# A change to a kernel

A Trainium2 kernel in raw Bass. Each change is traced through the code before it is run; then its result is given, and at the end why.

## The inputs

From the reference program:

~~~python
kernel_name = 'mk_gnn_preln_d1_gnn_r8_3d1fe4'
_drawn_inputs = setup_inputs
def setup_inputs(seed: int=0):
    np.random.seed(seed)
    _w = jnp.asarray
    def _rec_inputs():
        import jax
        import jax.numpy as jnp
        _gk = jax.random.key(seed)
        x = -0.0002117 + 1 * jax.random.normal(jax.random.fold_in(_gk, 1), (12500, 256), jnp.float32)
        src = jax.random.randint(jax.random.fold_in(_gk, 2), (200000,), 0, 12500, jnp.int32)
        dst = jax.random.randint(jax.random.fold_in(_gk, 3), (200000,), 0, 12500, jnp.int32)
        _o = jnp.argsort(dst, stable=True)
        src = src[_o]
        dst = dst[_o]
        return (x, src, dst)
    x, src, dst = _rec_inputs()
    def _L0_gnn_setup():
        import jax, jax.numpy as jnp
        import numpy as np
        N = 12500
        D = 256
        E = 37500
        BN_EPS = 1e-05
        def _batchnorm(x, gamma, beta):
            mean = jnp.mean(x, axis=0)
            var = jnp.var(x, axis=0)
            return (x - mean) * jax.lax.rsqrt(var + BN_EPS) * gamma + beta
        key = jax.random.key(seed)
        ks = jax.random.split(key, 8)
        h = jax.random.normal(ks[0], (N, D), dtype=jnp.float32)
        edge_index = jax.random.randint(ks[1], (2, E), 0, N, dtype=jnp.int64)
        W1 = jax.random.normal(ks[2], (D, 2 * D), dtype=jnp.float32) / np.sqrt(D)
        b1 = jnp.zeros((2 * D,), dtype=jnp.float32)
        g1 = jnp.ones((2 * D,), dtype=jnp.float32)
        bt1 = jnp.zeros((2 * D,), dtype=jnp.float32)
        W2 = jax.random.normal(ks[3], (2 * D, D), dtype=jnp.float32) / np.sqrt(2 * D)
        b2 = jnp.zeros((D,), dtype=jnp.float32)
        g2 = jnp.ones((D,), dtype=jnp.float32)
        bt2 = jnp.zeros((D,), dtype=jnp.float32)
        eps_gin = jnp.zeros((), dtype=jnp.float32)
        return {'h': h, 'edge_index': edge_index, 'W1': W1, 'b1': b1, 'g1': g1, 'bt1': bt1, 'W2': W2, 'b2': b2, 'g2': g2, 'bt2': bt2, 'eps_gin': eps_gin}
    _L0_gnn_all = _L0_gnn_setup()
    _L0_gnn_in = {k: v for k, v in _L0_gnn_all.items() if k in ('W1', 'b1', 'g1', 'bt1', 'W2', 'b2', 'g2', 'bt2', 'eps_gin')}
    del _L0_gnn_all
    return {'x': x, 'src': src, 'dst': dst, 'L0_gnn_W1': _L0_gnn_in['W1'], 'L0_gnn_b1': _L0_gnn_in['b1'], 'L0_gnn_g1': _L0_gnn_in['g1'], 'L0_gnn_bt1': _L0_gnn_in['bt1'], 'L0_gnn_W2': _L0_gnn_in['W2'], 'L0_gnn_b2': _L0_gnn_in['b2'], 'L0_gnn_g2': _L0_gnn_in['g2'], 'L0_gnn_bt2': _L0_gnn_in['bt2'], 'L0_gnn_eps_gin': _L0_gnn_in['eps_gin']}
def setup_inputs(seed=0):
    import zlib
    import numpy as np
    out = dict(_drawn_inputs(seed))
    spreads = {'L0_gnn_b1': (0.0, 0.8),
     'L0_gnn_g1': (1.0, 0.2),
     'L0_gnn_bt1': (0.0, 0.302),
     'L0_gnn_b2': (0.0, 0.8),
     'L0_gnn_g2': (1.0, 0.2),
     'L0_gnn_bt2': (0.0, 0.1)}
    factors = {}
    for name, (base, spread) in spreads.items():
        noise = np.random.default_rng([zlib.crc32(name.encode()), seed]).standard_normal(out[name].shape)
        drawn = base * np.exp(spread * noise) if base else spread * noise
        out[name] = jnp.asarray(drawn.astype(out[name].dtype))
    for name, factor in factors.items():
        out[name] = (out[name] * factor).astype(out[name].dtype)
    return out
~~~

## The kernel

This version passes the check below. Parts that the changes do not touch are left out, as marked.

~~~python
import concourse.bass as bass
from concourse import mybir
from contextlib import ExitStack
P = 128
D = 256
F = 512
DB, FB = D // P, F // P
GT = 8
PG = 2
SLOTS = GT * PG
RG = 4
W = 96
HALF = (W - 1) / 2
LN_EPS = BN_EPS = 1e-5
BANK = 512
Q = 4
QN = Q * P
TB = 3
XU = 8
XW = Q * D
X_FIRST = 4
X_EARLY = 16
SP_QUARTERS = 11
ACT_QUARTERS = 5
H_FROM = 30
H_NODES = 14
HB = 4
ROW_BUFS = 3
PIECE = 16
ROW_BYTES = 4 * D
def ceil(a, b):
    return -(-a // b)
def build(nc, x, src, dst, W1, b1, g1, bt1, W2, b2, g2, bt2, eps_gin, out):
    f32, i32 = mybir.dt.float32, mybir.dt.int32
    ALU = mybir.AluOpType
    ACT = mybir.ActivationFunctionType
    X = mybir.AxisListType.X
    N, E = x.shape[0], src.shape[0]
    NI = ceil(E, P * SLOTS)
    NT = ceil(N, P)
    assert NI == NT and NI >= 4 and N % 4 == 0 and NI * PG <= BANK
    LASTN = N - P * (NT - 1)
    NG, NE = NI * PG, NI * SLOTS
    TILES = ceil(E, P)
    assert ceil(TILES, GT) == NG
    EB = ceil(NE, P)
    FULLB = E // (P * P)
    RROWS = E // P - FULLB * P
    REDGE = E % P
    NZ = NT * P + W
    GW = max(w for w in range(1, BANK + 1) if N % w == 0)
    NW = N // GW
    NQF, NQ = N // QN, ceil(N, QN)
    TAILN = N - NQF * QN
    assert NT % Q == 2 and TAILN == P + LASTN
    ctx = ExitStack()
    with ctx:
        def sb(name, shape, dt=f32):
            return ctx.enter_context(nc.sbuf_tensor(name, shape, dt))
        def sem(name):
            return ctx.enter_context(nc.semaphore(name))
        at_dram = nc.dram_tensor("row_at", (EB, P, P), i32, kind="Internal").ap()
        x_bytes = x.rearrange("n d -> (n d)").bitcast(mybir.dt.uint8)
        h_dram = nc.dram_tensor("h_rows", (N, D), f32, kind="Internal").ap()
        h_bytes = h_dram.rearrange("n d -> (n d)").bitcast(mybir.dt.uint8)
        H_ACT = H_FROM - 1
        def quarters(q, n):
            return q * n // 4
# ... lines 69 to 75 left out
        SP_X = len(sp_groups)
# ... lines 77 to 87 left out
        t_dram = nc.dram_tensor("t_T", (NQ, P, FB, QN), f32, kind="Internal").ap()
# ... lines 89 to 91 left out
        WORK = 7 * XW
        ONCE = [n_early, n_w1, n_sel, n_tb, n_zt, D]
        MAIN = [WORK, sum(ONCE), 2 * EB * P + NE, 3 * GT * D]
        AHEAD2 = NQF - 1
        U_AT = X_EARLY * XW
        X_AFTER_T = (WORK + sum(ONCE[:3])) // XW
        TIN_AT = sum(MAIN[:3]) + GT * D
# ... lines 99 to 136 left out
        ident = sb("ident", [P, P])
# ... lines 138 to 182 left out
        ps = ctx.enter_context(nc.psum_tensor("ps", [P, 8, BANK], f32))
        win_ps = [ps[0:W, b, 0:D] for b in (0, 1)]
        winT_ps = ps[:, 2, 0:DB * W].rearrange("p (f w) -> p f w", w=W)
        hT_ps, hT_last = (a.rearrange("p (f n) -> p f n", n=P) for a in (ps[:, 3, 0:D], ps[:, 7, P:P + D]))
        t_ps = [ps[:, 4 + b, :] for b in range(TB)]
        tr_ps = [[ps[:, 2 + b, :] for b in (0, 1)], [ps[:, 4 + b, :] for b in (0, 1)]]
        misc_ps = ps[:, 6, :]
        base_ps = ps[:, 1, 0:NG]
        zero_ps = ps[:, 0, :].rearrange("p (f n) -> p f n", f=DB)
        prm_ps = ps[:, 5, P:P + 18]
        iota_ps = ps[:, 7, 0:W]
        flag_ps = ps[0:1, 5, 0:P]
        g_ps = ps[:, 0:2, :]
        c_ps = [[ps[:, 2 * b + f, :] for f in range(DB)] for b in (0, 1)]
        o_ps = [ps[:, 4 + 2 * b:6 + 2 * b, :] for b in (0, 1)]
        s_ident, s_iota, s_pad, s_zero, s_w = (sem(n) for n in ("s_ident", "s_iota", "s_pad", "s_zero", "s_w"))
        s_apart = sem("s_apart")
        s_first, s_firstf, s_firstT = sem("s_first"), sem("s_firstf"), sem("s_firstT")
        s_tab = [sem("s_tab_src"), sem("s_tab_dst")]
        s_prm, s_par = sem("s_prm"), sem("s_par")
        s_tabf, s_tr, s_trc = ([sem(f"{a}_{b}") for b in ("src", "dst")] for a in ("s_tabf", "s_tr", "s_trc"))
        s_base, s_pre, s_flagT, s_flag = sem("s_base"), sem("s_pre"), sem("s_flagT"), sem("s_flag")
        s_gd, s_gi, s_gr, s_gs, s_gh, s_gm, s_gp, s_gv, s_gq, s_gend = (
            sem(n) for n in ("s_gd", "s_gi", "s_gr", "s_gs", "s_gh", "s_gm", "s_gp", "s_gv", "s_gq", "s_gend"))
        s_idx0, s_idx = sem("s_idx0"), sem("s_idx")
        s_rows = [sem(f"s_rows{r}") for r in range(RG)]
        s_sprows = [sem(f"s_sprows{b}") for b in range(ROW_BUFS)]
        s_actrows = [sem(f"s_actrows{b}") for b in range(ROW_BUFS)]
        s_actat = [sem(f"s_actat{b}") for b in (0, 1)]
        s_spat = [sem(f"s_spat{b}") for b in (0, 1)]
        s_at, s_atd = sem("s_at"), sem("s_atd")
        s_pl = [sem(f"s_pl{b}") for b in range(HB)]
        s_hd = [sem(f"s_hd{b}") for b in range(HB)]
        s_pbn, s_pmv, s_psd, s_prs, s_pst, s_pn = (sem(n) for n in ("s_pbn", "s_pmv", "s_psd", "s_prs", "s_pst", "s_pn"))
        s_bn, s_mv, s_sd, s_rstd, s_st, s_h, s_sel, s_agg, s_add = (
            sem(n) for n in ("s_bn", "s_mv", "s_sd", "s_rstd", "s_st", "s_h", "s_sel", "s_agg", "s_add"))
        s_xt = [sem("s_xt_even"), sem("s_xt_odd")]
        s_ev, s_wT = sem("s_ev"), sem("s_wT")
        s_xbn, s_xmv, s_xsd, s_xrs, s_xst, s_hx, s_hT, s_hTc, s_zt, s_t, s_tb, s_tst, s_td = (
            sem(n) for n in ("s_xbn", "s_xmv", "s_xsd", "s_xrs", "s_xst", "s_hx", "s_hT", "s_hTc", "s_zt",
                             "s_t", "s_tb", "s_tst", "s_td"))
        s_td_full, s_td_tail = sem("s_td_full"), sem("s_td_tail")
        s_part1, s_part2 = sem("s_part1"), sem("s_part2")
        s_bn1, s_bn2, s_root1, s_root2 = sem("s_bn1"), sem("s_bn2"), sem("s_root1"), sem("s_root2")
        s_tin = [sem(f"s_tin{b}") for b in range(2)]
        s_u, s_c, s_y, s_yst = sem("s_u"), sem("s_c"), sem("s_y"), sem("s_yst")
        s_x = [sem(f"s_x{b}") for b in range(XU)]
        s_o = sem("s_o")
        s_rl, s_oT, s_sum = sem("s_rl"), sem("s_oT"), sem("s_sum")
        NTR = ceil(EB, 4)
        ZW = D
        ZV = 20 * ZW
        ZA = [ZV, ZV + NZ // 4, ZV + NZ * 5 // 12, NZ]
        def wait_apart(eng, s, value):
            eng.wait_ge(s, value)
            eng.sem_inc(s_apart, 1)
        def sp_tile(g, k):
            return g in sp_groups and k == GT - 1
        def act_tile(g, k):
            return g in act_groups and k == GT - 2
        def pool_tiles(g):
            return sum(not sp_tile(g, k) and not act_tile(g, k) for k in range(tiles_of(g)))
        def slot(g):
            return 4 if g % RG == 1 and g >= H_FROM else g % RG
        def rows_of(g, k):
            if sp_tile(g, k):
                return sp_rows[sp_groups.index(g) % ROW_BUFS]
            if act_tile(g, k):
                return act_rows[act_groups.index(g) % ROW_BUFS]
            return rows[slot(g)][:, k, :]
        def row_pieces(first, end, tiles):
            return [divmod(n, P // PIECE) for n in range(first, min(end, tiles * P // PIECE))]
        def batch_rows(b):
            return P if b < NQF else TAILN // 4
        def batch_parts(b):
            return row_parts(batch_rows(b))
        def batch_count(b):
            return 16 * sum(len(batch_parts(j)) for j in range(b % HB, b + 1, HB))
        def batch_nodes(a, b, first, end):
            return a[b * QN + 4 * first:b * QN + 4 * end, :].rearrange("(p j) d -> p j d", j=4)
        def wait_h(eng):
            for b in range(NQ - HB, NQ):
                wait_apart(eng, s_hd[b % HB], batch_count(b))
        def wait_rows(eng, g):
            eng.wait_ge(s_rows[g % RG], 16 * sum(pool_tiles(j) for j in range(g % RG, g + 1, RG)))
            if g in sp_groups:
                j = sp_groups.index(g)
                eng.wait_ge(s_sprows[j % ROW_BUFS], 16 * P * (j // ROW_BUFS + 1))
            if g in act_groups:
                j = act_groups.index(g)
                eng.wait_ge(s_actrows[j % ROW_BUFS], 16 * P * (j // ROW_BUFS + 1))
        def tiles_of(g):
            return min(GT, TILES - g * GT)
        TAB_LOADS = 16 * (bool(FULLB) + bool(RROWS) + bool(REDGE))
        def at_least(i, least):
            return not isinstance(i, int) or i >= least
        def over(eng, first, n, body):
            for i in range(min(first, n)):
                body(i)
            if n > first:
                with eng.Fori(first, n) as i:
                    body(i)
        def chunks(eng, un, n_full, body, tail):
            rounds = n_full // un
            def round_(r):
                for k in range(un):
                    body(r * un + k, k, r)
            if rounds:
                over(eng, 1, rounds, round_)
            for q in range(rounds * un, n_full):
                body(q, q % un, q // un)
            if TAILN:
                tail(n_full, n_full % un, n_full // un)
        def x_place(q, rows_=P):
            if q == NQ - 1:
                return x_tail[0:rows_, :, :]
            return arena[0:rows_, q * XW:(q + 1) * XW].rearrange("p (b n) -> p b n", b=2)
        def last_order(i):
            return (NQF, TAILN // 4) if i == 0 else (i - 1, P)
        def row_parts(rows_):
            return [(0, rows_)] if rows_ % 16 == 0 else [(0, rows_ // 16 * 16), (rows_ // 16 * 16, rows_)]
        def x_loaded(i):
            return 16 * sum(len(row_parts(last_order(j)[1])) for j in range(i % XU, i + 1, XU))
        block = ctx.enter_context(nc.Block())
        @block.sync
        def _(sp):
# ... lines 309 to 333 left out
            def load_node_tile(c, n=P):
# ... lines 335 to 343 left out
                a = x if c < H_NODES else h_dram
                sp.dma_start(xt[c % 2][0:n, :], a[bass.ds(c * P, n), :]).then_inc(s_xt[c % 2], 16)
            def store_t(q):
                sp.wait_ge(s_tb, FB * (q + 1))
                if q < NQF:
                    sp.dma_start(t_dram[q, :, :, :], tb[:, :, :]).then_inc(s_td if q < NQF - 1 else s_td_full, 16)
                else:
                    sp.dma_start(t_dram[q, :, :, 0:TAILN], tb_last[:, :, :]).then_inc(s_td_tail, 16)
            def load_x(i):
                k, r = i % XU, i // XU
                if r:
                    sp.wait_ge(s_x[k], x_loaded(i - XU))
                q, n = last_order(i)
                for a, b in row_parts(n):
                    sp.dma_start(x_place(i)[a:b, :, :],
                                 x[q * QN + 4 * a:q * QN + 4 * b, :].rearrange("(p b k) d -> p b (k d)", b=2, k=2)
                                 ).then_inc(s_x[k], 16)
            def load_at(j):
                b, p = divmod(sp_groups[j] * GT + GT - 1, P)
                sp.dma_start(sp_at[j % 2], at_dram[b, p:p + 1, :]).then_inc(s_spat[j % 2], 16)
# ... lines 364 to 383 left out
            def pieces_of_pass(c):
                if c < H_NODES:
                    return row_pieces(quarters(SP_QUARTERS, c), quarters(SP_QUARTERS, c + 1), SP_X)
                c -= H_NODES
                return [(SP_X + j, m) for j, m in row_pieces(quarters(SP_QUARTERS, c), quarters(SP_QUARTERS, c + 1),
                                                            len(sp_groups) - SP_X)]
            def load_t(q, k, r, n=QN):
                if at_least(q, 2):
                    sp.wait_ge(s_u, FB * (q - 1))
                sp.dma_start(tin[:, k % 2, :, 0:n],
                             t_dram[bass.ds(q, 1), :, :, 0:n].rearrange("c p f n -> p (c f) n")
                             ).then_inc(s_tin[k % 2], 16)
            T_AHEAD = 2
# ... lines 397 to 418 left out
            store_t(NQF - 1)
            sp.wait_ge(s_add, NG)
            for q in range(X_FIRST):
                load_x(q)
# ... lines 423 to 425 left out
            for q in range(NQF):
# ... lines 427 to 430 left out
                if X_FIRST + q == X_AFTER_T:
                    sp.wait_ge(s_td_full, 16)
                    sp.wait_ge(s_td_tail, 16)
                if X_FIRST + q < min(X_EARLY, NQF):
                    load_x(X_FIRST + q)
            sp.wait_ge(s_td_tail, 16)
            load_t(NQF, NQF, 0, TAILN)
            last = [NQ - 1 - (NQ - 1 - b) % 2 for b in (0, 1)]
            at_u = U_AT // XW
            in_1, in_0 = ceil(TIN_AT + FB * QN, XW), (U_AT + 2 * FB * QN) // XW
            for m, end, s, v in ((in_1, NQF, s_u, FB * (last[1] + 1)),
                                 (in_0, in_1, s_u, FB * (last[0] + 1)),
                                 (at_u + 2, in_0, s_c, last[1] + 1),
                                 (at_u, at_u + 2, s_c, last[0] + 1)):
                for i in range(m, end):
                    sp.wait_ge(s, v)
                    load_x(i)
            sp.wait_ge(s_rl, 2 * DB)
            load_x(NQ - 1)
        @block.gpsimd
        def _(pool):
            nc.gpsimd.memset(tab_i[0][:, EB - 1, :], 0).then_inc(s_pad, 1)
            nc.gpsimd.memset(tab_i[1][:, EB - 1, :], N).then_inc(s_pad, 1)
            nc.gpsimd.memset(ident[:, :], 0.0).then_inc(s_ident, 1)
            pool.wait_ge(s_ident, 1)
            nc.gpsimd.affine_select(out=ident[:, :], in_=ident[:, :], compare_op=ALU.not_equal, fill=1.0, base=0,
                                    pattern=[[-1, P]], channel_multiplier=1).then_inc(s_ident, 1)
            nc.gpsimd.iota(sched, pattern=[[P, NI], [0, PG]], base=-P,
                           channel_multiplier=0).then_inc(s_iota, 1)
            nc.gpsimd.iota(iota_w[:, :], pattern=[[1, W]], base=0, channel_multiplier=0,
                           allow_small_or_imprecise_dtypes=True).then_inc(s_iota, 1)
            def gather(g):
                if g == PG:
                    pool.wait_ge(s_trc[1], NTR)
                    wait_apart(pool, s_trc[0], NTR)
                    wait_apart(pool, s_atd, 16)
                if g >= RG:
                    wait_apart(pool, s_agg, g - RG + 1)
                if g == H_FROM:
                    wait_h(pool)
                for k in range(tiles_of(g)):
                    if sp_tile(g, k) or act_tile(g, k):
                        continue
                    t = g * GT + k
                    if t == 0:
                        wait_apart(pool, s_idx0, 16)
                    if t == 1:
                        wait_apart(pool, s_idx, 1)
                    at = idx[:, t:t + 1] if g < PG else src_i[:, t:t + 1]
                    nc.gpsimd.indirect_dma_start(
                        out=rows[slot(g)][:, k, :], out_offset=None, in_=(x if g < H_FROM else h_dram)[:, :],
                        in_offset=bass.IndirectOffsetOnAxis(ap=at, axis=0)).then_inc(s_rows[g % RG], 16)
            for g in range(RG):
                gather(g)
            pool.wait_ge(s_flag, 1)
            ok = pool.value_load(flag[0:1, 0:1], min_val=0, max_val=1)
            with pool.If(ok < 1):
                nc.gpsimd.iota(g_iota, pattern=[[1, GW]], base=0, channel_multiplier=0,
                               allow_small_or_imprecise_dtypes=True).then_inc(s_iota, 1)
                with pool.Fori(0, TILES) as t:
                    wait_apart(pool, s_gi, t + 1)
                    nc.gpsimd.indirect_dma_start(
                        out=g_row, out_offset=None, in_=x[:, :],
                        in_offset=bass.IndirectOffsetOnAxis(ap=g_idx, axis=0)).then_inc(s_gr, 16)
            for g in range(RG, NG):
                gather(g)
            def store_out(i):
                pool.wait_ge(s_sum, i + 1)
                q, n = last_order(i)
                for a, b in row_parts(n):
                    nc.gpsimd.dma_start(
                        out[q * QN + 4 * a:q * QN + 4 * b, :].rearrange("(p b k) d -> p b (k d)", b=2, k=2),
                        x_place(i)[a:b, :, :]).then_inc(s_o, 16)
            for i in range(NQ):
                store_out(i)
            pool.wait_ge(s_o, 16 * sum(len(row_parts(last_order(i)[1])) for i in range(NQ)))
        @block.vector
        def _(dve):
            V = nc.vector
            def partial_moments(rows_of, stats, s_stats):
                for r, o in zip(rows_of, stats):
                    last = V.bn_stats(o, r)
                last.then_inc(s_stats, 1)
            def moments(stats, mean_var, s_stats, s_mean, v):
                wait_apart(dve, s_stats, v)
                for o, m in zip(stats, mean_var):
                    last = V.bn_aggr(m, o)
                last.then_inc(s_mean, 1)
            def scale_and_shift(mean, std, shift, s_root, s_inv, s_done, v):
                dve.wait_ge(s_root, v)
                V.reciprocal(std, std).then_inc(s_inv, 1)
                dve.wait_ge(s_inv, v)
                V.scalar_tensor_tensor(shift, mean, -1.0, std, ALU.mult, ALU.mult).then_inc(s_done, 1)
            done = [0]
            def own(instruction):
                done[0] += 1
                instruction.then_inc(s_par, 1)
                dve.wait_ge(s_par, done[0])
            def zero(first, end):
                for n in range(first, end):
                    last = V.tensor_copy(aggT[:, :, n * ZW:(n + 1) * ZW], zero_ps)
                return last
            own(V.memset(row0, 0.0))
            own(V.memset(row0[0:1, :], 1.0))
            own(V.memset(ps[:, 0, :], 0.0))
            zero(0, 2)
            dve.wait_ge(s_first, 16)
# ... lines 538 to 543 left out
            for b in range(NTR):
                w = min(4, EB - 4 * b) * P
                dve.wait_ge(s_tr[1], b + 1)
                V.tensor_copy(dst_f[:, 4 * b * P:4 * b * P + w], tr_ps[1][b % 2][:, 0:w]).then_inc(s_trc[1], 1)
            def statistics(g):
                n = tiles_of(g)
                wait_rows(dve, g)
                partial_moments([rows_of(g, k) for k in range(n)], [st[:, g % 2, k, :] for k in range(n)],
                                s_bn)
            def mean_and_var(g):
                if g >= 2:
                    dve.wait_ge(s_h, g - 1)
                n = tiles_of(g)
                moments([st[:, g % 2, k, :] for k in range(n)], [mv[:, g % 2, k, :] for k in range(n)], s_bn, s_mv,
                        g + 1)
            def one_over(std, s_root, s_inv, v):
                dve.wait_ge(s_root, v)
                V.reciprocal(std, std).then_inc(s_inv, 1)
            def shift_of(mean, std, shift, s_inv, s_done, v):
                dve.wait_ge(s_inv, v)
                V.scalar_tensor_tensor(shift, mean, -1.0, std, ALU.mult, ALU.mult).then_inc(s_done, 1)
            def inverse(g):
                one_over(mv[:, g % 2, :, 1], s_sd, s_rstd, g + 1)
            def shift(g):
                shift_of(mv[:, g % 2, :, 0], mv[:, g % 2, :, 1], nb[:, g % 2, :], s_rstd, s_st, g + 1)
            def selection(g):
                if g >= 2:
                    dve.wait_ge(s_agg, g - 1)
                V.tensor_tensor(sel[:, g % 2, :, :],
                                rel[:, g * GT:(g + 1) * GT].unsqueeze(2).to_broadcast([P, GT, W]),
                                iota_ps.unsqueeze(1).to_broadcast([P, GT, W]), ALU.is_equal).then_inc(s_sel, 1)
            zero(8, 20).then_inc(s_zero, 1)
            statistics(0)
# ... lines 577 to 587 left out
            own(V.tensor_scalar(chk[:, 2:3], chk[:, 0:1], -1.0, 2 * HALF, ALU.mult, ALU.add))
            V.tensor_reduce(chk[:, 3:4], chk[:, 1:3], X, ALU.min).then_inc(s_pre, 1)
            statistics(1)
            dve.wait_ge(s_flagT, 2)
# ... lines 592 to 595 left out
            dve.wait_ge(s_par, done[0] + 2)
            V.tensor_copy(base_i[:, :], misc_ps[0:1, 0:NG]).then_inc(s_pre, 1)
            dve.wait_ge(s_flag, 1)
            ok = dve.value_load(flag[0:1, 0:1], min_val=0, max_val=1)
            dve.wait_ge(s_zero, 4)
            dve.wait_ge(s_pre, 2)
            with dve.If(ok < 1):
                dve.wait_ge(s_iota, 3)
                V.memset(g_nb, 0.0).then_inc(s_gd, 1)
                with dve.Fori(0, TILES) as t:
                    own = t * (4 + 2 * NW) + 1
                    dve.wait_ge(s_gd, own)
                    V.tensor_copy(g_idx, src_i[:, bass.ds(t, 1)]).then_inc(s_gi, 1)
                    V.tensor_copy(g_dst, dst_f[:, bass.ds(t, 1)]).then_inc(s_gd, 1)
                    dve.wait_ge(s_gr, 16 * t + 16)
                    V.bn_stats(g_stat, g_row).then_inc(s_gd, 1)
# ... lines 612 to 631 left out
            def add_window(w):
                at = dve.value_load(base_i[0:1, w:w + 1], min_val=0, max_val=NT * P)
                dve.wait_ge(s_wT, w + 1)
                if w >= 1:
                    dve.wait_ge(s_add, w)
                z = aggT[:, :, bass.ds(at, W)]
                V.tensor_tensor(z, z, winT_ps, ALU.add).then_inc(s_add, 1)
            def rows_of_node_tile(c):
                return P if c < NT - 1 else LASTN
            def statistics_node_tile(c):
                n = rows_of_node_tile(c)
                dve.wait_ge(s_xt[c % 2], 16 * (c // 2) + 16)
                partial_moments([xt[c % 2][0:n, :]], [xst[0:n, :]], s_xbn)
            def mean_and_var_node_tile(c):
                n = rows_of_node_tile(c)
                if c >= 1:
                    dve.wait_ge(s_hx, c)
                moments([xst[0:n, :]], [xmv[0:n, :]], s_xbn, s_xmv, c + 1)
            def inverse_node_tile(c):
                n = rows_of_node_tile(c)
                one_over(xmv[0:n, 1:2], s_xsd, s_xrs, c + 1)
            def shift_node_tile(c):
                n = rows_of_node_tile(c)
                shift_of(xmv[0:n, 0:1], xmv[0:n, 1:2], xnb[0:n, :], s_xrs, s_xst, c + 1)
            def z_tile(c):
                n, q, at = rows_of_node_tile(c), c // Q, c % Q * P
                dve.wait_ge(s_hT, c + 1)
                dve.wait_ge(s_add, min(PG * (c + 2), NG))
                if q >= 2 and c % Q == 0:
                    dve.wait_ge(s_t, FB * (q - 1))
                hT = hT_ps if c < NT - 1 else hT_last
                V.scalar_tensor_tensor(zt[q % 2][:, :, at:at + n], hT[:, :, 0:n], eps1[:, 0:1],
                                       aggT[:, :, c * P:c * P + n], ALU.mult, ALU.add).then_inc(s_zt, 1)
            def t_stats(q, m):
                dve.wait_ge(s_tb, FB * q + m + 1)
                t = tb if q < NQF else tb_last
                at = 3 + 6 * (q - NQF + 1)
                o = st1[:, m, q * 6:q * 6 + 6] if q < NQF - 1 else last1[:, m, at:at + 6]
                V.bn_stats(o, t[:, m, :]).then_inc(s_tst, 1)
            def statistics_batch(b):
                n = batch_rows(b)
                dve.wait_ge(s_pl[b % HB], batch_count(b))
                partial_moments([hb[b % HB][0:n, j, :] for j in range(4)], [pst[0:n, j, :] for j in range(4)], s_pbn)
            def mean_and_var_batch(b):
                n = batch_rows(b)
                if b >= 2:
                    dve.wait_ge(s_pn, b - 1)
                moments([pst[0:n, j, :] for j in range(4)], [pmv[0:n, b % 2, j, :] for j in range(4)], s_pbn, s_pmv,
                        b + 1)
            def inverse_batch(b):
                one_over(pmv[0:batch_rows(b), b % 2, :, 1], s_psd, s_prs, b + 1)
            def shift_batch(b):
                n = batch_rows(b)
                shift_of(pmv[0:n, b % 2, :, 0], pmv[0:n, b % 2, :, 1], pnb[0:n, b % 2, :], s_prs, s_pst, b + 1)
            def first_chunks_moments(last_, stats_, f, chunks_, s_part):
                V.bn_aggr(last_[:, f, 1:3], stats_[:, f, 0:chunks_ * 6]).then_inc(s_part, 1)
            def as_partial(last_, blocks, chunks_, s_part):
                dve.wait_ge(s_part, blocks + 1)
                V.tensor_scalar(last_[:, :, 2], last_[:, :, 2], float(chunks_ * QN), None, ALU.mult).then_inc(s_part, 1)
            def step(g):
                if 2 <= g < H_FROM:
                    statistics(g)
                if g % 2 == 0 and 0 <= (g - 4) // 2 < H_NODES:
                    statistics_node_tile((g - 4) // 2)
                if g <= H_FROM:
                    inverse(g - 1)
                if g % 2 == 1 and 0 <= (g - 5) // 2 < H_NODES:
                    inverse_node_tile((g - 5) // 2)
                if 0 <= g - 2 < NQ:
                    inverse_batch(g - 2)
                if g < H_FROM:
                    mean_and_var(g)
                if g % 2 == 0 and 0 <= (g - 4) // 2 < H_NODES:
                    mean_and_var_node_tile((g - 4) // 2)
                if g <= H_FROM:
                    shift(g - 1)
                if g % 2 == 1 and 0 <= (g - 5) // 2 < H_NODES:
                    shift_node_tile((g - 5) // 2)
                if 0 <= g - 2 < NQ:
                    shift_batch(g - 2)
                q, m = divmod(g - 2 * PG * Q, PG * Q)
                if q >= 0 and m < FB:
                    t_stats(q, m)
                if g >= 4:
                    add_window(g - 4)
                selection(g)
                if g % 2 == 1 and g >= 7:
                    z_tile((g - 7) // 2)
                if g - 1 < NQ:
                    statistics_batch(g - 1)
                    mean_and_var_batch(g - 1)
            for g in range(1, NG - 4):
                step(g)
            a, c, q = NG - 4, NT - 4, NQF - 2
            selection(a)
            add_window(a - 4)
            add_window(a - 3)
            z_tile(c - 1)
            t_stats(q, 0)
            selection(a + 1)
            add_window(a - 2)
            t_stats(q, 1)
            add_window(a - 1)
            z_tile(c)
            t_stats(q, 2)
            selection(a + 2)
            add_window(a)
            t_stats(q, 3)
            V.memset(last1[:, :, 0], float((NQF - 1) * QN)).then_inc(s_part1, 1)
            V.memset(last2[:, :, 0], float(AHEAD2 * QN)).then_inc(s_part2, 1)
            dve.wait_ge(s_tst, FB * (NQF - 1))
            for m in range(FB):
                first_chunks_moments(last1, st1, m, NQF - 1, s_part1)
            as_partial(last1, FB, NQF - 1, s_part1)
            selection(a + 3)
            add_window(a + 1)
            z_tile(c + 1)
            for m in range(2):
                t_stats(NQF - 1, m)
            add_window(a + 2)
            for m in range(2, FB):
                t_stats(NQF - 1, m)
            add_window(a + 3)
            z_tile(c + 2)
            z_tile(c + 3)
            for m in range(FB):
                t_stats(NQF, m)
            def batch_norm(last_, mean_var, gT, btT, scale, shift, tmp, blocks, s_own, s_root, s_part, s_stats, v):
                dve.wait_ge(s_part, blocks + 2)
                dve.wait_ge(s_stats, v)
                for f in range(blocks):
                    last = V.bn_aggr(mean_var[:, f, :], last_[:, f, :])
                last.then_inc(s_own, 1)
                dve.wait_ge(s_root, 1)
                V.reciprocal(tmp[:, :], tmp[:, :]).then_inc(s_own, 1)
                dve.wait_ge(s_own, 2)
                V.tensor_tensor(scale[:, :], tmp[:, :], gT, ALU.mult).then_inc(s_own, 1)
# ... lines 769 to 771 left out
                V.tensor_tensor(shift[:, :], btT, tmp[:, :], ALU.subtract).then_inc(s_own, 1)
            batch_norm(last1, mv1, g1T, bt1T, sc1, sh1, tmp1, FB, s_bn1, s_root1, s_part1, s_tst, FB * NQ)
            def y_chunk(q):
                n = QN if q < NQF else TAILN
                dve.wait_ge(s_c, q + 1)
                for f in range(DB):
                    y = aggT[:, f, q * QN:q * QN + n]
                    last = V.scalar_tensor_tensor(y, c_ps[q % 2][f][:, 0:n], b2T[:, f:f + 1], y, ALU.add, ALU.add)
                last.then_inc(s_y, 1)
                dve.wait_ge(s_y, q + 1)
                for f in range(DB):
                    at = 3 + 6 * (q - AHEAD2)
                    o = st2[:, f, q * 6:q * 6 + 6] if q < AHEAD2 else last2[:, f, at:at + 6]
                    last = V.bn_stats(o, aggT[:, f, q * QN:q * QN + n])
                last.then_inc(s_yst, 1)
            for q in range(AHEAD2):
# ... lines 788 to 795 left out
            def residual(i):
                n = last_order(i)[1]
                dve.wait_ge(s_x[i % XU], x_loaded(i))
                dve.wait_ge(s_oT, i + 1)
                V.tensor_tensor(x_place(i, n), o_ps[i % 2][0:n, :, :], x_place(i, n), ALU.add).then_inc(s_sum, 1)
            for i in range(NQ):
                residual(i)
        @block.scalar
        def _(act):
            S = nc.scalar
            act.preload_act_table(ACT.Sqrt)
            def zero_step(n):
                S.memzero(aggT[:, :, ZA[n]:ZA[n + 1]]).then_inc(s_zero, 1)
# ... lines 809 to 818 left out
            def root(g):
                act.wait_ge(s_mv, g + 1)
                var = mv[:, g % 2, :, 1]
                S.activation(var, var, ACT.Sqrt, bias=LN_EPS).then_inc(s_sd, 1)
            def rows_of_node_tile(c):
                return P if c < NT - 1 else LASTN
            def root_node_tile(c):
                n = rows_of_node_tile(c)
                act.wait_ge(s_xmv, c + 1)
                S.activation(xmv[0:n, 1:2], xmv[0:n, 1:2], ACT.Sqrt, bias=LN_EPS).then_inc(s_xsd, 1)
            def normalise(g, first=0, end=GT):
                if first == 0:
                    act.wait_ge(s_st, g + 1)
                n = tiles_of(g)
                for k in range(first, min(end, n)):
                    last = S.activation(rows_of(g, k), rows_of(g, k), ACT.Relu,
                                        bias=nb[:, g % 2, k:k + 1], scale=mv[:, g % 2, k, 1:2])
                if end >= n:
                    last.then_inc(s_h, 1)
            def root_batch(b):
                n = batch_rows(b)
                act.wait_ge(s_pmv, b + 1)
                S.activation(pmv[0:n, b % 2, :, 1], pmv[0:n, b % 2, :, 1], ACT.Sqrt, bias=LN_EPS).then_inc(s_psd, 1)
            def norm_batch(b):
                n = batch_rows(b)
                act.wait_ge(s_pst, b + 1)
                for j in range(4):
                    last = S.activation(hb[b % HB][0:n, j, :], hb[b % HB][0:n, j, :], ACT.Relu,
                                        bias=pnb[0:n, b % 2, j:j + 1], scale=pmv[0:n, b % 2, j, 1:2])
                last.then_inc(s_pn, 1)
            def store_batch(b):
                act.wait_ge(s_pn, b + 1)
                for first, end in batch_parts(b):
                    act.dma_start(batch_nodes(h_dram, b, first, end), hb[b % HB][first:end, :, :]
                                  ).then_inc(s_hd[b % HB], 16)
            def load_batch(b):
                act.wait_ge(s_hd[b % HB], batch_count(b - HB))
                for first, end in batch_parts(b):
                    act.dma_start(hb[b % HB][first:end, :, :], batch_nodes(x, b, first, end)).then_inc(s_pl[b % HB], 16)
            def norm_node_tile(c):
                n = rows_of_node_tile(c)
                act.wait_ge(s_xst, c + 1)
                if c >= 1:
                    act.wait_ge(s_hT, c)
                S.activation(hx[0:n, :], xt[c % 2][0:n, :], ACT.Relu, bias=xnb[0:n, :], scale=xmv[0:n, 1:2]
                             ).then_inc(s_hx, 1)
            def keep_hT(c):
                n = rows_of_node_tile(c)
                act.wait_ge(s_zt, c + 1)
                hT = hT_ps if c < NT - 1 else hT_last
                S.copy(aggT[:, :, c * P:c * P + n], hT[:, :, 0:n]).then_inc(s_hTc, 1)
            def keep_window(w):
                act.wait_ge(s_agg, w + 1)
                if w >= 2:
                    act.wait_ge(s_wT, w - 1)
                S.copy(win_sb[w % 2], win_ps[w % 2]).then_inc(s_ev, 1)
            def t_and_b1(q, m):
                act.wait_ge(s_t, FB * q + m + 1)
                if 1 <= q < NQF:
                    if m == 0:
                        act.wait_ge(s_td, 16 * q)
                    act.wait_ge(s_tst, FB * (q - 1) + m + 1)
                t, n = (tb, QN) if q < NQF else (tb_last, TAILN)
                S.activation(t[:, m, :], t_ps[(FB * q + m) % TB][:, 0:n], ACT.Identity, bias=b1T[:, m:m + 1], scale=1.0
                             ).then_inc(s_tb, 1)
            root(0)
            zero_step(2)
# ... lines 886 to 894 left out
            def load_at(j):
                b, p = divmod(act_groups[j] * GT + GT - 2, P)
                act.dma_start(act_at[j % 2], at_dram[b, p:p + 1, :]).then_inc(s_actat[j % 2], 16)
# ... lines 898 to 916 left out
            def step(g):
                if 0 <= g - 3 < NQ:
                    store_batch(g - 3)
                if HB <= g < NQ:
                    load_batch(g)
                if g <= H_FROM:
                    normalise(g - 1)
                if g < H_FROM:
                    root(g)
                if g == H_ACT:
                    wait_h(act)
                if g >= H_ACT:
                    for j, m in row_pieces(quarters(ACT_QUARTERS, g - H_ACT), quarters(ACT_QUARTERS, g - H_ACT + 1),
                                           len(act_groups)):
                        load_rows(j, m)
                if g % 2 == 0 and g >= 4:
                    if (g - 4) // 2 < H_NODES:
                        root_node_tile((g - 4) // 2)
                    if g >= 8:
                        keep_hT((g - 8) // 2)
                if g >= 2:
                    keep_window(g - 2)
                if g % 2 == 1 and 0 <= (g - 5) // 2 < H_NODES:
                    norm_node_tile((g - 5) // 2)
                q, m = divmod(g - 2 * PG * Q + 1, PG * Q)
                if q >= 0 and m < FB:
                    t_and_b1(q, m)
                if 0 <= g - 2 < NQ:
                    norm_batch(g - 2)
                if g - 1 < NQ:
                    root_batch(g - 1)
            for g in range(1, NG - 4):
                step(g)
            a, c, q = NG - 4, NT - 4, NQF - 2
            keep_window(a - 2)
            keep_hT(c - 2)
            t_and_b1(q, 1)
            keep_window(a - 1)
            t_and_b1(q, 2)
            keep_hT(c - 1)
            keep_window(a)
            t_and_b1(q, 3)
            keep_hT(c)
            keep_window(a + 1)
            keep_hT(c + 1)
            for m in range(2):
                t_and_b1(NQF - 1, m)
            keep_window(a + 2)
            for m in range(2, FB):
                t_and_b1(NQF - 1, m)
            keep_window(a + 3)
            for m in range(FB):
                t_and_b1(NQF, m)
            keep_hT(c + 2)
            keep_hT(c + 3)
            def batch_root(mean_var, tmp, s_own, s_root):
                act.wait_ge(s_own, 1)
                S.activation(tmp[:, :], mean_var[:, :, 1], ACT.Sqrt, bias=BN_EPS).then_inc(s_root, 1)
            batch_root(mv1, tmp1, s_bn1, s_root1)
            act.wait_ge(s_bn1, 5)
            def relu1(q, k, r, n=QN):
                act.wait_ge(s_tin[k % 2], 32 * r + 16 * (k // 2) + 16)
                if at_least(q, 2):
                    act.wait_ge(s_c, q - 1)
                for f in range(FB):
                    S.activation(u[:, k % 2, f, 0:n], tin[:, k % 2, f, 0:n], ACT.Relu, bias=sh1[:, f:f + 1],
                                 scale=sc1[:, f:f + 1]).then_inc(s_u, 1)
# ... lines 984 to 986 left out
            def relu2(i):
                q, n = last_order(i)
                if i >= 2:
                    act.wait_ge(s_oT, i - 1)
                for f in range(DB):
                    S.activation(rl[i % 2][:, f, 0:4 * n], aggT[:, f, q * QN:q * QN + 4 * n], ACT.Relu,
                                 bias=sh2[:, f:f + 1], scale=sc2[:, f:f + 1]).then_inc(s_rl, 1)
            for i in range(NQ):
                relu2(i)
        @block.tensor
        def _(pe):
            T = nc.tensor
            pe.wait_ge(s_ident, 2)
            pe.wait_ge(s_firstf, 1)
            T.transpose(misc_ps[:, 0:SLOTS], first_f, ident[0:SLOTS, 0:SLOTS]).then_inc(s_firstT, 1)
            def table(n, banks):
                pe.wait_ge(s_tabf[n], 1)
                for b in banks:
                    if b >= 2:
                        pe.wait_ge(s_trc[n], b - 1)
                    for m in range(min(4, EB - 4 * b)):
                        last = T.transpose(tr_ps[n][b % 2][:, m * P:(m + 1) * P], tab_f[n][:, 4 * b + m, :],
                                           ident[:, :])
                    last.then_inc(s_tr[n], 1)
            table(1, range(NTR))
            table(0, range(1))
            pe.wait_ge(s_trc[1], NTR)
            pe.wait_ge(s_par, 2)
            T.matmul(misc_ps[:, 0:NG], row0, dst_f[:, 0:NE:GT], start=True, stop=True).then_inc(s_base, 1)
            table(0, range(1, NTR))
            def aggregate(g):
                if g >= 2:
                    pe.wait_ge(s_ev, g - 1)
                pe.wait_ge(s_sel, g + 1)
                if g < H_FROM:
                    pe.wait_ge(s_h, g + 1)
                else:
                    wait_rows(pe, g)
                n = tiles_of(g)
                for k in range(n):
                    last = T.matmul(win_ps[g % 2], sel[:, g % 2, k, :], rows_of(g, k),
                                    start=k == 0, stop=k == n - 1)
                last.then_inc(s_agg, 1)
            def transpose_window(w):
                pe.wait_ge(s_ev, w + 1)
                if w >= 1:
                    pe.wait_ge(s_add, w)
                for f in range(DB):
                    last = T.transpose(winT_ps[:, f, :], win_sb[w % 2][:, f * P:(f + 1) * P], ident[0:W, 0:W])
                last.then_inc(s_wT, 1)
            def transpose_h(c):
                n = P if c < NT - 1 else LASTN
                if c < H_NODES:
                    pe.wait_ge(s_hx, c + 1)
                else:
                    pe.wait_ge(s_xt[c % 2], 16 * (c // 2 + 1))
                h = hx if c < H_NODES else xt[c % 2]
                if 1 <= c < NT - 1:
                    pe.wait_ge(s_hTc, c)
                if c == NT - 1:
                    pe.wait_ge(s_sel, NG)
                hT = hT_ps if c < NT - 1 else hT_last
                for f in range(DB):
                    last = T.transpose(hT[:, f, 0:n], h[0:n, f * P:(f + 1) * P], ident[0:n, 0:n])
                last.then_inc(s_hT, 1)
            def times_W1(q, m, first=0, end=Q):
                pe.wait_ge(s_zt, min(Q * q + end, NT))
                if FB * q + m >= TB:
                    pe.wait_ge(s_tb, FB * q + m - TB + 1)
                a, b = first * P, min(end * P, QN if q < NQF else TAILN)
                for k in range(DB):
                    last = T.matmul(t_ps[(FB * q + m) % TB][:, a:b], W1s[:, k, m * P:(m + 1) * P], zt[q % 2][:, k, a:b],
                                    start=k == 0, stop=k == DB - 1)
                if end == Q:
                    last.then_inc(s_t, 1)
            pe.wait_ge(s_prm, 16 * 7)
            T.transpose(prm_ps, prm[:, :], ident[0:18, 0:18]).then_inc(s_flagT, 1)
            pe.wait_ge(s_pre, 1)
            T.transpose(flag_ps, chk[:, 3:4], ident[:, :]).then_inc(s_flagT, 1)
            pe.wait_ge(s_flag, 1)
            ok = pe.value_load(flag[0:1, 0:1], min_val=0, max_val=1)
            with pe.If(ok < 1):
                with pe.Fori(0, TILES) as t:
                    wait_apart(pe, s_gh, t + 1)
                    with pe.Fori(0, NW) as w:
                        pe.wait_ge(s_gm, t * NW + w + 1)
                        for f in range(DB):
                            last = T.matmul(g_ps[:, f, 0:GW], g_h[:, f * P:(f + 1) * P], g_sel, start=True, stop=True)
                        last.then_inc(s_gp, 1)
                pe.wait_ge(s_gend, 1)
            def step(g):
                if g % 2 == 1 and g >= 7:
                    transpose_h((g - 7) // 2)
                aggregate(g - 1)
                if g >= 3:
                    transpose_window(g - 3)
                q, m = divmod(g - 2 * PG * Q + 2, PG * Q)
                if q >= 0 and m < FB:
                    times_W1(q, m)
            pe.wait_ge(s_w, 16)
            for g in range(1, NG - 4):
                step(g)
            a, c, q = NG - 4, NT - 4, NQF - 2
            transpose_window(a - 3)
            aggregate(a - 1)
            transpose_h(c - 1)
            times_W1(q, 2)
            transpose_window(a - 2)
            aggregate(a)
            transpose_window(a - 1)
            times_W1(q, 3)
            transpose_h(c)
            aggregate(a + 1)
            transpose_window(a)
            transpose_h(c + 1)
            transpose_window(a + 1)
            for m in range(TB):
                times_W1(NQF - 1, m)
            aggregate(a + 2)
            transpose_h(c + 2)
            times_W1(NQF - 1, 3)
            transpose_h(c + 3)
            transpose_window(a + 2)
            aggregate(a + 3)
            transpose_window(a + 3)
            for m in range(FB):
                times_W1(NQF, m)
            def keep_warm(n, bank):
                for _ in range(n):
                    T.matmul(ps[:, bank, 0:P], ident[:, :], ident[:, :], start=True, stop=True)
            keep_warm(26, 1)
            pe.wait_ge(s_w, 32)
            def times_W2(q, k, r, n=QN):
                if at_least(q, 2):
                    pe.wait_ge(s_y, q - 1)
                for m in range(DB):
                    for f in range(FB):
                        if m == 0:
                            pe.wait_ge(s_u, FB * q + f + 1)
                        last = T.matmul(c_ps[k % 2][m][:, 0:n], W2s[:, f, m * P:(m + 1) * P], u[:, k % 2, f, 0:n],
                                        start=f == 0, stop=f == FB - 1)
                last.then_inc(s_c, 1)
            chunks(pe, 4, NQF, times_W2, lambda q, k, r: times_W2(q, k, r, TAILN))
            keep_warm(16, 7)
            def transpose_out(i):
                n = last_order(i)[1]
                if i >= 2:
                    pe.wait_ge(s_sum, i - 1)
                for f in range(DB):
                    pe.wait_ge(s_rl, DB * i + f + 1)
                    for m in range(4):
                        at = (m % 2) * D + f * P
                        last = T.transpose(o_ps[i % 2][0:n, m // 2, at:at + P],
                                           rl[i % 2][:, f, m:4 * n:4], ident[:, :])
                last.then_inc(s_oT, 1)
            for i in range(NQ):
                transpose_out(i)
_INS = ["x", "src", "dst", "L0_gnn_W1", "L0_gnn_b1", "L0_gnn_g1", "L0_gnn_bt1", "L0_gnn_W2", "L0_gnn_b2",
        "L0_gnn_g2", "L0_gnn_bt2", "L0_gnn_eps_gin"]
def kernel(**inputs):
# ... lines 1147 to 1151 left out
    for name in _INS:
# ... lines 1153 to 1156 left out
        args.append(nc.dram_tensor(f"in_{name}", a.shape, mybir.dt.from_np(a.dtype), kind="ExternalInput").ap())
    out = nc.dram_tensor("out", inputs["x"].shape, mybir.dt.float32, kind="ExternalOutput").ap()
# ... lines 1159 to 1162 left out
~~~

## The check

Each version is built for the chip and then run in the instruction-level simulator with its race detector on. The run must end, and the outputs must be finite and agree with the reference within bounds. A version can fail by a data race, a semaphore race, a deadlock, NaN or inf, wrong values, a read of memory that it has not written, or a refusal by the build. The simulator fills memory that was never written with NaN and refuses most reads of bytes that still belong to an earlier tile.

## Change 1, to the kernel above

~~~diff
--- before.py
+++ after.py
@@ -25,6 +25,8 @@
 H_FROM = 30
 H_NODES = 14
 HB = 4
+LAST = 4
+HALF_G = GT // 2
 ROW_BUFS = 3
 PIECE = 16
 ROW_BYTES = 4 * D
@@ -206,6 +208,7 @@
             sem(n) for n in ("s_gd", "s_gi", "s_gr", "s_gs", "s_gh", "s_gm", "s_gp", "s_gv", "s_gq", "s_gend"))
         s_idx0, s_idx = sem("s_idx0"), sem("s_idx")
         s_rows = [sem(f"s_rows{r}") for r in range(RG)]
+        s_half = [[sem(f"s_half{g}_{h}") for h in (0, 1)] for g in range(LAST)]
         s_sprows = [sem(f"s_sprows{b}") for b in range(ROW_BUFS)]
         s_actrows = [sem(f"s_actrows{b}") for b in range(ROW_BUFS)]
         s_actat = [sem(f"s_actat{b}") for b in (0, 1)]
@@ -240,6 +243,8 @@
             return g in sp_groups and k == GT - 1
         def act_tile(g, k):
             return g in act_groups and k == GT - 2
+        def half_rows(g, k):
+            return s_half[g - NG + LAST][k // HALF_G]
         def pool_tiles(g):
             return sum(not sp_tile(g, k) and not act_tile(g, k) for k in range(tiles_of(g)))
         def slot(g):
@@ -447,6 +452,15 @@
                     load_x(i)
             sp.wait_ge(s_rl, 2 * DB)
             load_x(NQ - 1)
+            def store_out(i):
+                sp.wait_ge(s_sum, i + 1)
+                q, n = last_order(i)
+                for a, b in row_parts(n):
+                    sp.dma_start(out[q * QN + 4 * a:q * QN + 4 * b, :].rearrange("(p b k) d -> p b (k d)", b=2, k=2),
+                                 x_place(i)[a:b, :, :]).then_inc(s_o, 16)
+            for i in range(NQ):
+                store_out(i)
+            sp.wait_ge(s_o, 16 * sum(len(row_parts(last_order(i)[1])) for i in range(NQ)))
         @block.gpsimd
         def _(pool):
             nc.gpsimd.memset(tab_i[0][:, EB - 1, :], 0).then_inc(s_pad, 1)
@@ -479,7 +493,8 @@
                     at = idx[:, t:t + 1] if g < PG else src_i[:, t:t + 1]
                     nc.gpsimd.indirect_dma_start(
                         out=rows[slot(g)][:, k, :], out_offset=None, in_=(x if g < H_FROM else h_dram)[:, :],
-                        in_offset=bass.IndirectOffsetOnAxis(ap=at, axis=0)).then_inc(s_rows[g % RG], 16)
+                        in_offset=bass.IndirectOffsetOnAxis(ap=at, axis=0)
+                        ).then_inc(s_rows[g % RG] if g < NG - LAST else half_rows(g, k), 16)
             for g in range(RG):
                 gather(g)
             pool.wait_ge(s_flag, 1)
@@ -494,16 +509,6 @@
                         in_offset=bass.IndirectOffsetOnAxis(ap=g_idx, axis=0)).then_inc(s_gr, 16)
             for g in range(RG, NG):
                 gather(g)
-            def store_out(i):
-                pool.wait_ge(s_sum, i + 1)
-                q, n = last_order(i)
-                for a, b in row_parts(n):
-                    nc.gpsimd.dma_start(
-                        out[q * QN + 4 * a:q * QN + 4 * b, :].rearrange("(p b k) d -> p b (k d)", b=2, k=2),
-                        x_place(i)[a:b, :, :]).then_inc(s_o, 16)
-            for i in range(NQ):
-                store_out(i)
-            pool.wait_ge(s_o, 16 * sum(len(row_parts(last_order(i)[1])) for i in range(NQ)))
         @block.vector
         def _(dve):
             V = nc.vector
@@ -743,14 +748,12 @@
             for m in range(FB):
                 first_chunks_moments(last1, st1, m, NQF - 1, s_part1)
             as_partial(last1, FB, NQF - 1, s_part1)
-            selection(a + 3)
             add_window(a + 1)
             z_tile(c + 1)
-            for m in range(2):
+            selection(a + 3)
+            for m in range(FB):
                 t_stats(NQF - 1, m)
             add_window(a + 2)
-            for m in range(2, FB):
-                t_stats(NQF - 1, m)
             add_window(a + 3)
             z_tile(c + 2)
             z_tile(c + 3)
@@ -959,11 +962,9 @@
             keep_hT(c)
             keep_window(a + 1)
             keep_hT(c + 1)
-            for m in range(2):
+            for m in range(FB):
                 t_and_b1(NQF - 1, m)
             keep_window(a + 2)
-            for m in range(2, FB):
-                t_and_b1(NQF - 1, m)
             keep_window(a + 3)
             for m in range(FB):
                 t_and_b1(NQF, m)
@@ -1020,10 +1021,12 @@
                 pe.wait_ge(s_sel, g + 1)
                 if g < H_FROM:
                     pe.wait_ge(s_h, g + 1)
-                else:
+                elif g < NG - LAST:
                     wait_rows(pe, g)
                 n = tiles_of(g)
                 for k in range(n):
+                    if g >= NG - LAST and k % HALF_G == 0:
+                        pe.wait_ge(half_rows(g, k), 16 * min(HALF_G, n - k))
                     last = T.matmul(win_ps[g % 2], sel[:, g % 2, k, :], rows_of(g, k),
                                     start=k == 0, stop=k == n - 1)
                 last.then_inc(s_agg, 1)
@@ -1087,6 +1090,9 @@
             for g in range(1, NG - 4):
                 step(g)
             a, c, q = NG - 4, NT - 4, NQF - 2
+            def keep_warm(n, bank, at=0):
+                for _ in range(n):
+                    T.matmul(ps[:, bank, at:at + P], ident[:, :], ident[:, :], start=True, stop=True)
             transpose_window(a - 3)
             aggregate(a - 1)
             transpose_h(c - 1)
@@ -1096,24 +1102,26 @@
             transpose_window(a - 1)
             times_W1(q, 3)
             transpose_h(c)
+            transpose_window(a)
+            for m in range(TB):
+                times_W1(NQF - 1, m, 0, Q - 1)
             aggregate(a + 1)
-            transpose_window(a)
             transpose_h(c + 1)
             transpose_window(a + 1)
             for m in range(TB):
-                times_W1(NQF - 1, m)
+                times_W1(NQF - 1, m, Q - 1, Q)
+            times_W1(NQF - 1, 3)
             aggregate(a + 2)
             transpose_h(c + 2)
-            times_W1(NQF - 1, 3)
             transpose_h(c + 3)
             transpose_window(a + 2)
+            keep_warm(8, 7, 3 * P)
             aggregate(a + 3)
+            keep_warm(3, 7, 3 * P)
             transpose_window(a + 3)
+            keep_warm(10, 7, 3 * P)
             for m in range(FB):
                 times_W1(NQF, m)
-            def keep_warm(n, bank):
-                for _ in range(n):
-                    T.matmul(ps[:, bank, 0:P], ident[:, :], ident[:, :], start=True, stop=True)
             keep_warm(26, 1)
             pe.wait_ge(s_w, 32)
             def times_W2(q, k, r, n=QN):
~~~

### Trace

1. The hunks, in order.
 - New constants `LAST = 4`, `HALF_G = 4`.
 - Eight semaphores `s_half[g][h]`.
 - `half_rows(g, k)` maps the last four groups to them.
 - `store_out` and its closing wait on `s_o` move from `pool` to `sp`.
 - The gathers of groups from `NG - LAST` increment `s_half` instead of `s_rows`.
 - Vector tail: `selection(a + 3)` moves below `z_tile(c + 1)`; all four `t_stats(NQF - 1, m)` come before `add_window(a + 2)`.
 - Scalar tail: four `t_and_b1(NQF - 1, m)` before `keep_window(a + 2)`.
 - `aggregate` waits on `s_half` per half group.
 - TensorE tail: `keep_warm` is defined earlier with `at`; `times_W1(NQF - 1, m)` is split into columns 0:384 and 384:512; order altered; three bursts `keep_warm(8|3|10, 7, 3 * P)` write bank 7, columns 384:512.

2. Numbers. N = 12500 and E = 200000 give NT = NI = 98, NG = 196, TILES = 1563, NQF = 24, NQ = 25, TAILN = 212, LASTN = 84. The tail has a = 192, c = 94, q = 22.

3. Half-group counts. Groups 192 to 194 have 8 tiles, so each half gathers 4 × 16 = 64, and the wait is `16 * min(HALF_G, n - k)` = 64. Group 195 has 1563 − 1560 = 3 tiles: one wait for 48, three gathers. Each wait is for the full total of its semaphore, so no partial count can pass. The lines that make `sp_groups` and `act_groups` are left out; if one held a group from 192 to 194, a half would be short. The printed lines do not settle that, and no fault is claimed. `s_rows` counts up to group 191 are sums over earlier groups only and stay the same. The printed semaphores number about 117, plus 8, under the 256 on the core, of which some are reserved.

4. Does the row buffer of a late group get overwritten early? `gather` still waits `s_agg` ≥ g − 3, which is untouched, and each `aggregate` increments `s_agg` after its last matmul. Closed.

5. `store_out` on `sp`. It waits `s_sum` ≥ i + 1, which `residual(i)` increments after writing `x_place(i)`. Could the loads that precede it on the queue hang? The last, `load_x(NQ - 1)`, waits `s_rl` ≥ 4, met by `relu2(0)` and `relu2(1)`, which wait for no output store. Places are distinct per i (`q * XW`, or `x_tail`), so no load reuses a stored place. Destination and source have the shapes of the passing loads, and the tail's 53 rows split into 48 and 5. The final wait is 16 × 26 = 416 over 26 transfers. No hang here.

6. TensorE tail by hand: tw189, agg191, th93, W1(22,2), tw190, agg192, tw191, W1(22,3), th94, tw192, W1(23,0..2) columns 0:384, agg193, th95, tw193, W1(23,0..2) columns 384:512, W1(23,3), agg194, th96, th97, tw194, warm 8, agg195, warm 3, tw195, warm 10, W1(24,·).

7. Does the early split hang? It waits `s_zt` ≥ min(92 + 3, 98) = 95, hence `z_tile(94)`: this needs `s_hT` 95 (th94, issued before) and `s_add` 192 (`add_window(191)`, fed by tw191, issued before). It also waits `s_tb` 90, 91, 92, from `t_and_b1(22,1..3)`, fed by W1(22,3) at the latest. Met.
 The rest: th95 needs `s_hTc` 95, from `keep_hT(94)` after `z_tile(94)`. tw193 needs `s_add` 193, from `add_window(192)` after tw192. The second split needs `s_zt` 96: `z_tile(95)` needs `s_add` 194, from tw193. W1(23,3) needs `s_tb` 93, from `t_and_b1(23,0)` after `s_t` 93. tw194 needs `s_ev` 195: `keep_window(194)` now follows `t_and_b1(23,3)`, and W1(23,3) precedes it on the PE. th97 needs `s_sel` 196; `selection(195)` waits `s_agg` 194, from agg193, and stands after `z_tile(95)`. tw195 needs `s_add` 195, after four `t_stats(23,·)`, whose `s_tb` reaches 96. No cycle.

8. Is the split legal on the accumulation bits? Columns 0:384 of banks 6, 4, 5 finish k = 0, 1 first. The second part's `start` clears bits of the whole bank but not data, as the Trainium skill's PSUM page states; it overwrites then adds on 384:512 only. The first columns are complete and survive. `s_t` rises only where `end == Q`, so no reader enters between. The moving operand `zt[1]` columns 0:384 and the write of `z_tile(95)` at 384:512 are disjoint.

9. Bank 7. `iota_ps` is columns 0:96, `hT_last` columns 128:384, and the bursts write 384:512. No bytes overlap. Does some engine read the bank meanwhile? The Trainium skill's PSUM page says a collision goes by bank and quadrant: a TensorE write beside a VectorE read at disjoint columns raises the error. The code respects this: `if c == NT - 1: pe.wait_ge(s_sel, NG)` holds the write of `hT_last` until the reads of `iota_ps` in the same bank end, although columns differ.

10. Bursts of 8 and 3. All selections are over by th97's wait. The next readers of bank 7 are `z_tile(97)` and `keep_hT(97)`. `z_tile(97)` waits `s_add` ≥ min(198, 196) = 196, so it follows `add_window(195)`, which waits `s_wT` 196, raised by tw195. Both bursts precede tw195, and matmuls complete in program order. These two are ordered.

11. Burst of 10. It is issued right after tw195 and waits on nothing. From the same `s_wT` 196 the vector engine goes through `add_window(195)`, `z_tile(96)` (bank 3) and `z_tile(97)`, whose `hT[:, :, 0:n]` is `hT_last`, bank 7. Does a line make the vector engine wait for the burst? The burst increments no semaphore; the next TensorE increment is `s_t` 97 after W1(24,0), which itself waits `s_zt` ≥ 98, that is, for `z_tile(97)`. Does a line make the burst wait for `z_tile(97)`? The `s_zt` wait stands after the burst. Neither way is there an order: ten writes to bank 7 and the read of bank 7, on partitions 0 to 127, run side by side.

12. `keep_hT(97)` follows `t_and_b1(24,·)` on the scalar queue, which waits `s_t` ≥ 97; that lies after the burst, so it closes. `keep_warm(26, 1)` comes after tw195, which waited for `keep_window(195)`, the last reader of bank 1 before it.

13. Weighing. Waits can all be met, counts agree on the printed lines and values survive, since columns 128:384 are not written. What remains is the burst `keep_warm(10, 7, 3 * P)` against `z_tile(97)` in bank 7: unordered on every schedule, and near in time because both start from tw195. The expected outcome is a reported PSUM bank conflict. The doubt is whether the detector counts disjoint columns; the guard on `s_sel` in the passing kernel speaks for it.

Verdict before the run: it fails with a data race (chance of passing: 22 in 100).

### Result

The version failed with a data race.

~~~text
PsumBankConflict: PSUM bank conflict (core 0): DVE READ(ps) and the earlier PE WRITE(ps) both use PSUM bank 7, partitions 0-31, and nothing orders them: the earlier instruction is PE instruction #2400 and engine DVE is only synchronized with PE instructions through #2390.
Prior Instruction I-24679 :  PE Matmult out=[dt.float32@ps_set+3968:[[4096, 128], [1, 128]]] in=[dt.float32@ident_set:[[128, 128], [1, 128]], dt.float32@ident_set:[[128, 128], [1, 128]]] start_tensor_calc=True stop_tensor_calc=True tile_size=(128, 128) tile_position=(0, 0) 
Current Instruction I-15231 : DVE TensorScalarPtr wait:S[s_add]>=196 out=[dt.float32@arena_set+12808:[[25000, 128], [512, 2], [1, 84]]] in=[dt.float32@ps_set+3712:[[4096, 128], [128, 2], [1, 84]], dt.float32@eps1_set:[[1, 128], [1, 1]], dt.float32@aggT_set+12416:[[25280, 128], [12640, 2], [1, 84]]] op0=AluOpType.mult reverse0=False op1=AluOpType.add reverse1=False apply_transpose=False is_tensor_scalar_addr=False is_scalar_tensor_tensor=True is_tensor_tensor_scan=False negate_second_output=False  update:S[s_zt]++1
~~~

## Trying a fix

Step 11 found this: PE #2400 is the last matmul of `keep_warm(10, 7, 3 * P)`, at 3968 = 7 * 512 + 384; DVE, waiting `s_add` >= 196, reads `hT_last` at 3712, ordered only through #2390. The burst can go to a bank whose readers are all ordered; bank 1's last reader before it precedes tw195.

~~~diff
--- before.py
+++ after.py
@@ -1120,5 +1120,5 @@
             keep_warm(3, 7, 3 * P)
             transpose_window(a + 3)
-            keep_warm(10, 7, 3 * P)
+            keep_warm(10, 1)
             for m in range(FB):
                 times_W1(NQF, m)
~~~

tw195 waits `s_ev` >= 196, so `keep_window(195)` has finished reading bank 1 before the burst, and the next reader is `y_chunk(0)`, after `s_c` 1. The existing `keep_warm(26, 1)` uses the same columns. The bursts of 8 and 3 stay, both ordered by `s_wT` 196. No count changes. The run had already passed `aggregate(195)`, so the half-group waits were met; the remaining risk is mainly the moved output stores. Chance of passing: 92 in 100.

The patched version passed the check.

The run confirms that the moved burst is ordered and that the waits are met; it was not run on a chip. The patch cures the fault: `pe.wait_ge(s_ev, w + 1)` in tw195 already covers bank 1's last scalar read, so no wait is added. All ten fillers stay in their place in the queue; only their bank and columns change, from bank 7, columns 384:512, to bank 1, columns 0:128. No printed line shows another place to mend. The moved `store_out` and the split `times_W1` passed along with it, neither tested alone.

## Why change 1 failed

The rule that decides the case is that a conflict goes by bank and partitions, whatever the columns; step 9 states it, and the message reports the conflict in those terms.

Before the change, TensorE wrote nothing to bank 7 between `transpose_h(97)` and the `s_zt` wait in `times_W1(NQF, 0)`. Its next write there, `keep_warm(16, 7)`, comes after that wait.

On a chip, where the two accesses overlap in time, the PSUM page gives status 1004 and wrong data for the reader. Whether this burst would overlap was not run.

The trace in hindsight. The trace reached the real cause, and step 11 decided it. Step 10 holds too: the bursts of 8 and 3 stay in bank 7 in the patched version, which passes. The result settles step 13's doubt: disjoint columns in one bank do count. Step 3 left open the lines that make `sp_groups` and `act_groups`; the patched version keeps the half-group waits and passes, so no half is short. It likewise keeps the moved `store_out`, whose final wait of 416 in step 5 is met, and the split of step 8.

To carry over. When filler matmuls are added to a PSUM bank, list every other engine's access to that bank on the partitions that the fillers write, at any column, and find what orders each one before the first filler or after the last. Fillers that increment nothing are ordered before such an access by an increment on a later TensorE matmul, transpose or drain that the accessing engine waits for, directly or through a chain of waits.
